# A change to a kernel

A Trainium2 kernel in Tile. Each change is traced through the code before it is run; then its result is given, and at the end why.

## The inputs

The reference program's inputs, by name, type and shape:

~~~text
L0_attn_x: float32 [16, 512, 128]
L0_attn_ln1_w: float32 [4, 128]
L0_attn_ln1_b: float32 [4, 128]
L0_attn_attn_w: float32 [4, 128, 384]
L0_attn_attn_b: float32 [4, 384]
L0_attn_aproj_w: float32 [4, 128, 128]
L0_attn_aproj_b: float32 [4, 128]
L0_attn_ln2_w: float32 [4, 128]
L0_attn_ln2_b: float32 [4, 128]
L0_attn_fc_w: float32 [4, 128, 512]
L0_attn_fc_b: float32 [4, 512]
L0_attn_mproj_w: float32 [4, 512, 128]
L0_attn_mproj_b: float32 [4, 128]
L0_ffn_router_w: float32 [8, 128]
L0_ffn_w_gate: float32 [8, 128, 256]
L0_ffn_w_up: float32 [8, 128, 256]
L0_ffn_w_down: float32 [8, 256, 128]
L1_attn_W_qkv: float32 [128, 3072]
L1_attn_W_out: float32 [1024, 128]
L1_ffn_router_weight: float32 [32, 128]
L1_ffn_router_bias: float32 [32]
L1_ffn_gate_w: float32 [32, 64, 128]
L1_ffn_up_w: float32 [32, 64, 128]
L1_ffn_down_w: float32 [32, 128, 64]
L1_ffn_shared_gate_w: float32 [128, 128]
L1_ffn_shared_up_w: float32 [128, 128]
L1_ffn_shared_down_w: float32 [128, 128]
~~~

## The kernel

This version passes the check below. Parts that the changes do not touch are left out, as marked.

~~~python
import math
from contextlib import ExitStack
import numpy as np
import concourse.bass as bass
import concourse.tile as tile
from concourse import mybir
from concourse._compat import with_exitstack
F32 = mybir.dt.float32
BF16 = mybir.dt.bfloat16
AF = mybir.ActivationFunctionType
ALU = mybir.AluOpType
AX = mybir.AxisListType
P = 128
NB = 16
S = 512
T = S // 2
NBLK = S // P
L = 4
NE0, HID0, K0 = 8, 256, 2
NE1, K1, NG, KG = 32, 4, 4, 2
NCH = 8
DH = 64
EPS = 1e-5
BIG = 1e30
MAGIC = 12582912.0
TWO_PI_BELOW = 6.283185
STEPS_M, STEPS_0, STEPS_1 = 41, 13, 21
LAG = 3
C_DHT, C_CEN, C_ID, C_TURN, C_TURN0, C_DESC, C_MEAN, C_MEAN0, C_G = 0, 128, 256, 384, 512, 640, 672, 673, 674
C_END = C_G + S
V_AB, V_FB, V_LN1W, V_LN1B, V_PB, V_LN2W, V_LN2B, V_MB, V_END = 0, 3, 7, 8, 9, 10, 11, 12, 13
W_QKV, W_PROJ, W_FC, W_MP, W_END = 0, 3, 4, 8, 12
B_Q, B_K, B_O, B_END = 0, 1, 2, 3
SWAP = [(i + 16) % 32 for i in range(32)]
@with_exitstack
def recurrent_kernel(ctx: ExitStack, tc: tile.TileContext, a, out):
    nc = tc.nc
    const = ctx.enter_context(tc.tile_pool(name="const", bufs=1))
    dram = ctx.enter_context(tc.tile_pool(name="dram", bufs=1, space=bass.MemoryType.DRAM))
    wl = ctx.enter_context(tc.tile_pool(name="wl", bufs=L))
    wf = ctx.enter_context(tc.tile_pool(name="wf", bufs=1))
    small = ctx.enter_context(tc.tile_pool(name="small", bufs=4))
    cst = const.tile([P, C_END], F32, name="cst")
    nc.sync.dma_start(cst, a["cst"])
    rw0 = const.tile([P, NE0], F32, name="rw0")
    nc.sync.dma_start(rw0, a["rw0"])
    vec = const.tile([P, L, V_END], F32, name="vec")
    nc.sync.dma_start(vec, a["vec"])
    lw = []
    for l in range(L):
        t = wl.tile([P, W_END, P], F32, tag="lw", name=f"lw{l}")
        nc.sync.dma_start(t, a["lw"][l])
        lw.append(t)
    rw1 = const.tile([P, NE1], F32, name="rw1")
    nc.sync.dma_start(rw1, a["rw1"])
    rb1 = const.tile([P, NE1], F32, name="rb1")
    nc.sync.dma_start(rb1, a["rb1"])
    msk = const.tile([P, 2 * P], F32, name="msk")
    nc.sync.dma_start(msk, a["msk"])
    idb = const.tile([P, P], BF16, name="idb")
    nc.sync.dma_start(idb, a["idb"])
    sel0 = const.tile([3 * NE0, NE0 * P], BF16, name="sel0")
    nc.sync.dma_start(sel0, a["sel0"])
    sel1 = const.tile([3 * NE1, NE1 * DH], BF16, name="sel1")
    nc.sync.dma_start(sel1, a["sel"])
    dht = cst[:, C_DHT : C_DHT + P]
    centre = cst[:, C_CEN : C_CEN + P]
    ident = cst[:, C_ID : C_ID + P]
    mean_col = cst[:, C_MEAN : C_MEAN + 1]
    basis = cst[:, C_TURN : C_TURN + P]
    basis0 = cst[:, C_TURN0 : C_TURN0 + P]
    mean_col0 = cst[:, C_MEAN0 : C_MEAN0 + 1]
    filt = cst[:, C_G : C_G + S]
    def desc(n):
        return cst[:, C_DESC + 32 - n : C_DESC + 32]
    nhalf = const.tile([P, NBLK], F32, name="nhalf")
    nc.gpsimd.memset(nhalf, -0.5)
    x1, xn1, g1 = (
        [dram.tile([P, S], F32, name=f"{n}_{b}", tag=f"{n}_{b}") for b in range(NB)] for n in ("x1", "xn1", "g1")
    )
    bias = const.tile([P, L, 10], F32, name="bias")
    turned = const.tile([P, L, 2], F32, name="turned")
    def fold(l, pa, pc, pool):
        w, v = lw[l], vec[:, l, :]
        pb = pa(f"pb{l}")
        for j in range(3):
            nc.tensor.matmul(
                pb[:, j : j + 1], lhsT=w[:, W_QKV + j, :], rhs=v[:, V_LN1B : V_LN1B + 1], start=True, stop=True
            )
        for j in range(4):
            nc.tensor.matmul(
                pb[:, 3 + j : 4 + j], lhsT=w[:, W_FC + j, :], rhs=v[:, V_LN2B : V_LN2B + 1], start=True, stop=True
            )
        for j, c in enumerate((V_PB, V_MB)):
            nc.tensor.matmul(pb[:, 8 + j : 9 + j], lhsT=basis, rhs=v[:, c : c + 1], start=True, stop=True)
        nc.vector.tensor_add(bias[:, l, :7], pb[:, :7], v[:, V_AB : V_AB + 7])
        nc.vector.tensor_copy(turned[:, l, :], pb[:, 8:10])
        nc.vector.tensor_scalar(bias[:, l, 7:], bias[:, l, :3], 1.0 / (2.0 * math.pi), 0.25, ALU.mult, ALU.add)
        for first, n, c in ((W_QKV, 3, V_LN1W), (W_FC, 4, V_LN2W)):
            blk = w[:, first : first + n, :]
            nc.vector.tensor_scalar_mul(blk, blk, v[:, c : c + 1])
            pw = pc(f"pw{l}{n}")
            nc.tensor.matmul(pw[:, : n * P], lhsT=basis0, rhs=blk.rearrange("p j m -> p (j m)"), start=True, stop=True)
            nc.vector.tensor_copy(blk.rearrange("p j m -> p (j m)"), pw[:, : n * P])
        tr = pool.tile([P, 5, P], F32, tag="wt", name=f"wt{l}")
        trf = tr.rearrange("p j m -> p (j m)")
        pt = pa(f"pt{l}")
        nc.tensor.matmul(pt[:, :P], lhsT=w[:, W_PROJ, :], rhs=dht, start=True, stop=True)
        nc.scalar.copy(trf[:, :P], pt[:, :P])
        pt = pc(f"pm{l}")
        for j in range(4):
            nc.tensor.transpose(pt[:, j * P : (j + 1) * P], w[:, W_MP + j, :], ident)
        nc.scalar.copy(trf[:, P:], pt)
        for j0, n, first in ((0, 1, W_PROJ), (1, 4, W_MP)):
            pt = pa(f"pu{l}{n}")
            for j in range(n):
                nc.tensor.matmul(pt[:, j * P : (j + 1) * P], lhsT=tr[:, j0 + j, :], rhs=basis, start=True, stop=True)
            nc.vector.tensor_copy(w[:, first : first + n, :].rearrange("p j m -> p (j m)"), pt[:, : n * P])
    def norm(src, dst, sq, bank, name, xs=None, p="e"):
        if xs is not None:
            xc = bank(f"xc_{name}")
            nc.tensor.matmul(xc, lhsT=centre, rhs=src, start=True, stop=True)
            nc.scalar.activation(sq, xc, AF.Square)
            nc.scalar.copy(xs, xc)
        else:
            nc.scalar.activation(sq, src, AF.Square)
        pv = bank(f"pv_{name}")
        n = src.shape[-1] // P
        for k in range(n):
            nc.tensor.matmul(
                pv[:, k : k + 1],
                lhsT=sq[:, k * P : (k + 1) * P],
                rhs=mean_col if xs is not None else mean_col0,
                start=True,
                stop=True,
            )
        yield
        ve = small.tile([P, NBLK], F32, tag=f"ve{p}", name=f"ve_{name}", bufs=2)
        nc.vector.tensor_scalar_add(ve[:, :n], pv[:, :n], EPS)
        rs = small.tile([P, NBLK], F32, tag=f"rs{p}", name=f"rs_{name}", bufs=2)
        nc.gpsimd.tensor_tensor(rs[:, :n], in0=ve[:, :n], in1=nhalf[:, :n], op=ALU.pow)
        bc = bank(f"bc_{name}")
        for k in range(n):
            nc.tensor.matmul(
                bc[:, k * P : (k + 1) * P],
                lhsT=rs[:, k : k + 1].to_broadcast([P, P]),
                rhs=ident,
                start=True,
                stop=True,
            )
        nc.vector.tensor_mul(dst, bc[:, : n * P], src if xs is None else xs)
        yield
    def first_max(dst, work, ng, n, name):
        m = small.tile([P, ng], F32, tag="tkm", name=f"m_{name}")
        nc.vector.tensor_reduce(m, work, axis=AX.X, op=ALU.max)
        c = small.tile([P, ng, n], F32, tag="tkc", name=f"c_{name}")
        nc.vector.tensor_tensor(c, work, m.unsqueeze(2).to_broadcast([P, ng, n]), op=ALU.is_equal)
        nc.vector.tensor_tensor(c, c, desc(n).unsqueeze(1).to_broadcast([P, ng, n]), op=ALU.mult)
        cm = small.tile([P, ng], F32, tag="tkn", name=f"cm_{name}")
        nc.vector.tensor_reduce(cm, c, axis=AX.X, op=ALU.max)
        nc.vector.tensor_tensor(dst, c, cm.unsqueeze(2).to_broadcast([P, ng, n]), op=ALU.is_equal)
        return m
    def drop(work, oh):
        nc.vector.scalar_tensor_tensor(work, in0=oh, scalar=-3.0e38, in1=work, op0=ALU.mult, op1=ALU.add)
    def top_k(mask, work, ng, n, k, name):
        first_max(mask, work, ng, n, f"{name}0")
        last = mask
        for i in range(1, k):
            drop(work, last)
            last = small.tile([P, ng, n], F32, tag="tko", name=f"oh_{name}{i}")
            first_max(last, work, ng, n, f"{name}{i}")
            nc.vector.tensor_add(mask, mask, last)
    def to_rows(gates, n, pool, bank, tag, name):
        parts = small.tile([P, NBLK, 3, n], BF16, tag=f"gp{n}", name=f"gp_{name}", bufs=2)
        nc.vector.tensor_copy(parts[:, :, 0, :], gates)
        nc.vector.tensor_sub(gates, gates, parts[:, :, 0, :])
        nc.vector.tensor_copy(parts[:, :, 1, :], gates)
        nc.vector.tensor_sub(parts[:, :, 2, :], gates, parts[:, :, 1, :])
        gt = pool.tile([3 * n, S], BF16, tag=tag, name=f"gt_{name}", bufs=2)
        pg = bank(f"pt_{name}", BF16)
        for k in range(NBLK):
            nc.tensor.transpose(
                pg[: 3 * n, k * P : (k + 1) * P], parts[:, k, :, :].rearrange("p c e -> p (c e)"), idb
            )
        nc.scalar.copy(gt, pg[: 3 * n, :])
        return gt
    def ffn0(b, pool, ps, given):
        name = f"e{b}"
        x = pool.tile([P, S], F32, tag="x", name=f"x_{name}", bufs=2)
        nc.sync.dma_start(x, a["xT"][:, b * S : (b + 1) * S])
        xn = pool.tile([P, S], F32, tag="xn", name=f"xn_{name}", bufs=2)
        sq = pool.tile([P, S], F32, tag="h", name=f"sq_{name}", bufs=3)
        xs = pool.tile([P, S], F32, tag="h", name=f"xs_{name}", bufs=3)
        yield from norm(x, xn, sq, ps["b"], name, xs)
        pz = ps["b"](f"pz_{name}")
        nc.tensor.matmul(pz, lhsT=basis, rhs=xn, start=True, stop=True)
        z = pool.tile([P, S], F32, tag="z", name=f"z_{name}", bufs=4)
        nc.scalar.copy(z, pz)
        last = small.tile([P, L, 3], F32, tag="last", name=f"last_{name}", bufs=6)
        given[b] = [z, None, last]
# ... lines 201 to 206 left out
        work = small.tile([P, NBLK, NE0], F32, tag="wk0", name=f"wk_{name}", bufs=1)
        nc.vector.tensor_copy(work, plv)
        sg = small.tile([P, NBLK, NE0], F32, tag="sg0", name=f"sg_{name}", bufs=1)
        nc.scalar.activation(sg, work, AF.Sigmoid)
        mask = small.tile([P, NBLK, NE0], F32, tag="mk0", name=f"mk_{name}", bufs=1)
        top_k(mask, work, NBLK, NE0, K0, f"{name}tk")
        yield
        nc.vector.tensor_mul(sg, sg, mask)
        den = small.tile([P, NBLK], F32, tag="den", name=f"den_{name}")
        nc.vector.tensor_reduce(den, sg, axis=AX.X, op=ALU.add)
        nc.vector.tensor_scalar_add(den, den, 1e-10)
        nc.vector.reciprocal(den, den)
        nc.vector.tensor_tensor(sg, sg, den.unsqueeze(2).to_broadcast([P, NBLK, NE0]), op=ALU.mult)
        gt = to_rows(sg, NE0, pool, ps["b"], "gt0", name)
        yield
        acc = ps["acc"](f"acc_{name}")
        for e in range(NE0):
            w = wf.tile([P, 6, P], F32, tag="ew0", name=f"w_{name}{e}", bufs=3)
            nc.sync.dma_start(w, a["ew0"][e])
            gb = ps["b"](f"gb_{name}{e}")
            nc.tensor.matmul(gb, lhsT=sel0[:, e * P : (e + 1) * P], rhs=gt, start=True, stop=True)
            xg = pool.tile([P, S], F32, tag="xg", name=f"xg_{name}{e}", bufs=2)
            nc.vector.tensor_mul(xg, gb, xn)
            for c in range(HID0 // P):
                pg = ps["g"](f"pg_{name}{e}{c}")
                nc.tensor.matmul(pg, lhsT=w[:, c, :], rhs=xn, start=True, stop=True)
                pu = ps["u"](f"pu_{name}{e}{c}")
                nc.tensor.matmul(pu, lhsT=w[:, 2 + c, :], rhs=xg, start=True, stop=True)
                h = pool.tile([P, S], F32, tag="h", name=f"h_{name}{e}{c}", bufs=3)
                nc.scalar.activation(h, pg, AF.Silu)
                nc.vector.tensor_mul(h, pu, h)
                nc.tensor.matmul(
# ... lines 239 to 241 left out
                    start=(e == 0 and c == 0),
                    stop=(e == NE0 - 1 and c == HID0 // P - 1),
                )
            yield
        g0 = pool.tile([P, S], F32, tag="g0", name=f"g0_{name}", bufs=4)
        nc.scalar.activation(g0, acc, AF.Silu)
        given[b][1] = g0
        yield
    def route1(xn, pool, bank, name):
        pl = bank(f"pl_{name}")
        for k in range(NBLK):
            nc.tensor.matmul(
                pl[:, k * NE1 : (k + 1) * NE1], lhsT=xn[:, k * P : (k + 1) * P], rhs=rw1, start=True, stop=True
            )
        shape = [P, NBLK, NE1]
        sc = small.tile(shape, F32, tag="sc1", name=f"sc_{name}", bufs=1)
        nc.scalar.activation(sc, pl[:, : NBLK * NE1].rearrange("p (k e) -> p k e", e=NE1), AF.Sigmoid)
        sfc = small.tile(shape, F32, tag="sf1", name=f"sfc_{name}", bufs=1)
        nc.vector.tensor_tensor(sfc, sc, rb1.unsqueeze(1).to_broadcast(shape), op=ALU.add)
        gv = sfc.rearrange("p k (g i) -> p (k g) i", g=NG)
        n8 = NE1 // NG
        oh = small.tile([P, NBLK * NG, n8], F32, tag="oh1", name=f"oh_{name}", bufs=1)
        m1 = first_max(oh, gv, NBLK * NG, n8, f"{name}ga")
        rest = small.tile([P, NBLK * NG, n8], F32, tag="re1", name=f"re_{name}", bufs=1)
        nc.vector.scalar_tensor_tensor(rest, in0=oh, scalar=-3.0e38, in1=gv, op0=ALU.mult, op1=ALU.add)
        gs = small.tile([P, NBLK, NG], F32, tag="gs1", name=f"gs_{name}", bufs=1)
        gsf = gs.rearrange("p k g -> p (k g)")
        nc.vector.tensor_reduce(gsf, rest, axis=AX.X, op=ALU.max)
        nc.vector.tensor_add(gsf, gsf, m1)
        yield
        gm = small.tile([P, NBLK, NG], F32, tag="gm1", name=f"gm_{name}", bufs=1)
        top_k(gm, gs, NBLK, NG, KG, f"{name}gb")
        nc.vector.tensor_tensor(
            gv, gv, gm.rearrange("p k g -> p (k g)").unsqueeze(2).to_broadcast([P, NBLK * NG, n8]), op=ALU.mult
        )
        mask = small.tile(shape, F32, tag="mk1", name=f"mk_{name}", bufs=1)
        top_k(mask, sfc, NBLK, NE1, K1, f"{name}ge")
        nc.vector.tensor_mul(sc, sc, mask)
        den = small.tile([P, NBLK], F32, tag="den", name=f"den_{name}")
        nc.vector.tensor_reduce(den, sc, axis=AX.X, op=ALU.add)
        nc.vector.tensor_scalar_add(den, den, 1e-20)
        nc.vector.reciprocal(den, den)
        nc.vector.tensor_scalar_mul(den, den, 2.5)
        nc.vector.tensor_tensor(sc, sc, den.unsqueeze(2).to_broadcast(shape), op=ALU.mult)
        gt = to_rows(sc, NE1, pool, bank, "gt1", name)
        yield
        return gt
    def ffn1(b, pool, ps):
        name = f"m{b}"
        x = pool.tile([P, S], F32, tag="x", name=f"x_{name}", bufs=2)
        nc.sync.dma_start(x, x1[b])
        xn = pool.tile([P, S], F32, tag="xm", name=f"xn_{name}", bufs=2)
        sq = pool.tile([P, S], F32, tag="h", name=f"sq_{name}", bufs=3)
        xs = pool.tile([P, S], F32, tag="h", name=f"xs_{name}", bufs=3)
        yield from norm(x, xn, sq, ps["b"], name, xs)
        nc.sync.dma_start(xn1[b], xn)
        gt = yield from route1(xn, pool, ps["b"], name)
        acc = ps["acc"](f"acc_{name}")
        for c in range(NE1 // 2 + 1):
            shared = c == NE1 // 2
            w = wf.tile([P, 3, P], F32, tag="ew1", name=f"w_{name}{c}", bufs=4)
            nc.sync.dma_start(w, a["ew1"][c])
            pg = ps["g"](f"pg_{name}{c}")
            nc.tensor.matmul(pg, lhsT=w[:, 0, :], rhs=xn, start=True, stop=True)
            pu = ps["u"](f"pu_{name}{c}")
            nc.tensor.matmul(pu, lhsT=w[:, 1, :], rhs=xn, start=True, stop=True)
            h = pool.tile([P, S], F32, tag="h", name=f"h_{name}{c}", bufs=3)
            nc.scalar.activation(h, pg, AF.Silu)
            nc.vector.tensor_mul(h, pu, h)
            if not shared:
                gb = ps["b"](f"gb_{name}{c}")
                nc.tensor.matmul(gb, lhsT=sel1[:, c * P : (c + 1) * P], rhs=gt, start=True, stop=True)
                nc.vector.tensor_mul(h, gb, h)
            nc.tensor.matmul(acc, lhsT=w[:, 2, :], rhs=h, start=(c == 0), stop=shared)
            yield
        g = pool.tile([P, S], F32, tag="x", name=f"g_{name}", bufs=2)
        nc.scalar.activation(g, acc, AF.Silu)
        nc.sync.dma_start(g1[b], g)
        yield
    def mixer_layer(l, s, big, A, filt, last, bank, pool, name, p):
        first, last = last
        w = lw[l]
        qkv = big.rearrange("p (i c) t -> p i c t", c=4)
        sq, h, z = big[:, 1, :], big[:, 9, :], big[:, 0, :]
        yield from norm(s, h, sq, bank, f"{name}a", p=p)
        raw, steps, turns = qkv[:, :, 0, :], qkv[:, :, 1, :], qkv[:, :, 3, :]
        for i in range(3):
            if i != 1:
                bq = bank(f"pq_{name}{i}")
            pq = bq[:, i % 2 * T : (i % 2 + 1) * T]
            nc.tensor.matmul(pq, lhsT=w[:, W_QKV + i, :], rhs=h, start=True, stop=True)
            nc.scalar.activation(qkv[:, i, 0, :], pq, AF.Identity, bias=bias[:, l, i : i + 1])
            nc.sync.dma_start(qkv[8:, i, 2, :], qkv[: P - 8, i, 0, :])
            nc.sync.dma_start(qkv[:8, i, 2, :], qkv[P - 8 :, i, 0, :])
            nc.scalar.activation(
                qkv[:, i, 3, :], pq, AF.Identity, bias=bias[:, l, 7 + i : 8 + i], scale=1.0 / (2.0 * math.pi)
            )
        for i, n in ((0, 2), (2, 1)):
            at = slice(i, i + n)
            d = (raw[:, at, 1:T], raw[:, at, 0 : T - 1])
            nc.gpsimd.tensor_sub(steps[:, at, 1:T], *(d if i else d[::-1]))
            if not first:
                d = (raw[:, at, 0:1], last[:, at].unsqueeze(2))
                nc.gpsimd.tensor_sub(steps[:, at, 0:1], *(d if i else d[::-1]))
        if first:
            nc.gpsimd.memset(steps[:, :, 0:1], 0.0)
            nc.gpsimd.tensor_copy(last.unsqueeze(2), raw[:, :, T - 1 : T])
        yield
        n = A[:, 0:3, :]
        nc.vector.tensor_scalar_add(n, turns, MAGIC)
        nc.vector.scalar_tensor_tensor(turns, in0=n, scalar=-MAGIC, in1=turns, op0=ALU.add, op1=ALU.subtract)
        for i in range(3):
            nc.scalar.activation(
                qkv[:, i, 3, :], qkv[:, i, 3, :], AF.Sin, scale=TWO_PI_BELOW if i == 1 else -TWO_PI_BELOW
            )
        yield
        q, k, vv = (qkv[:, i, :, :] for i in range(3))
        g = pool.tile([P, T], F32, tag=f"gm{p}", name=f"g_{name}", bufs=1)
        nc.gpsimd.tensor_mul(A[:, 3, :], q[:, 0, :], k[:, 3, :])
        for i, op in ((1, "add"), (2, "sub"), (3, "sub")):
            nc.gpsimd.tensor_mul(g, q[:, i, :], k[:, 3 - i, :])
            getattr(nc.gpsimd, f"tensor_{op}")(A[:, 3, :], A[:, 3, :], g)
        def pairs(m):
            pr = pool.tile([P, 4, T], F32, tag=f"pr{p}", name=f"pr_{name}{m}", bufs=1)
# ... lines 366 to 386 left out
        py = bank(f"py_{name}")[:, :T]
# ... lines 388 to 392 left out
        s1 = pool.tile([P, T], F32, tag=f"s{p}", name=f"s1_{name}", bufs=2)
        nc.vector.scalar_tensor_tensor(
            s1, in0=po, scalar=turned[:, l, 0:1], in1=s, op0=ALU.add, op1=ALU.add
        )
        yield
        yield from norm(s1, h, sq, bank, f"{name}b", p=p)
        hid = A
        for j in range(4):
            if j % 2 == 0:
                bf = bank(f"pf_{name}{j}")
            pf = bf[:, j % 2 * T : (j % 2 + 1) * T]
            nc.tensor.matmul(pf, lhsT=w[:, W_FC + j, :], rhs=h, start=True, stop=True)
            nc.scalar.activation(hid[:, j, :], pf, AF.Gelu, bias=bias[:, l, 3 + j : 4 + j])
        yield
        pm = bank(f"pm_{name}")[:, :T]
        for j in range(4):
            nc.tensor.matmul(pm, lhsT=w[:, W_MP + j, :], rhs=hid[:, j, :], start=(j == 0), stop=(j == 3))
        s2 = pool.tile([P, T], F32, tag=f"s{p}", name=f"s2_{name}", bufs=2)
        nc.vector.scalar_tensor_tensor(
            s2, in0=pm, scalar=turned[:, l, 1:2], in1=s1, op0=ALU.add, op1=ALU.add
        )
        yield
        return s2
    def mixer_stream(seqs, half, pool, bank, p, given):
        at = slice(half * T, (half + 1) * T)
        for b in seqs:
            name = f"f{b}h{half}"
            while b not in given:
                yield
            z, _, last = given[b]
            s = z[:, at]
            for l in range(L):
                big = pool.tile([P, 12, T], F32, tag=f"big{p}", name=f"big_{name}l{l}")
                A = pool.tile([P, 4, T], F32, tag=f"A{p}", name=f"A_{name}l{l}")
                s = yield from mixer_layer(
                    l, s, big, A, filt[:, at], (half == 0, last[:, l, :]), bank, pool, f"{name}l{l}", p
                )
            while given[b][1] is None:
                yield
            x = pool.tile([P, T], F32, tag=f"xe{p}", name=f"x_{name}", bufs=1)
            nc.sync.dma_start(x, a["xT"][:, b * S + half * T : b * S + (half + 1) * T])
            g0 = given[b][1][:, at]
            pn = bank(f"pn_{name}")[:, :T]
            nc.tensor.matmul(pn, lhsT=basis, rhs=s, start=True, stop=True)
            nc.vector.tensor_mul(g0, pn, g0)
            nc.gpsimd.tensor_add(x, x, g0)
            nc.sync.dma_start(x1[b][:, at], x)
            yield
    with (
        tc.tile_pool(name="first", bufs=1) as pool,
        tc.tile_pool(name="psum1", bufs=1, space=bass.MemoryType.PSUM) as psum,
    ):
        def banks(tag, n=1, width=S):
            return lambda name, dtype=F32: psum.tile([P, S], dtype, tag=tag, name=name, bufs=n)[:, :width]
        ps = {t: banks(t, n) for t, n in (("b", 1), ("g", 1), ("u", 1), ("acc", 1))}
        mb = [banks(f"m{p}") for p in range(4)]
        for l in range(L):
            fold(l, ps["g"], ps["u"], pool)
        given = {}
        def steps(gens):
            for g in gens:
                yield from g
        mixers = [mixer_stream(range(p % 2, NB, 2), p // 2, pool, mb[p], p, given) for p in range(4)]
        for _ in steps(ffn0(b, pool, ps, given) for b in range(2)):
            pass
        def experts():
            for b in range(2, NB + 2):
                if b < NB:
                    yield from ffn0(b, pool, ps, given)
                if b >= 4:
                    yield from ffn1(b - 4, pool, ps)
        feed, due = experts(), 0.0
        for turn in range(STEPS_M * NB // 2 + 3 * LAG):
            pair = turn // STEPS_M
            rate = ((STEPS_0 if pair < 7 else 0) + (STEPS_1 if pair else 0)) / (2 * STEPS_M)
            for p in range(4):
                if 0 <= turn - p * LAG < STEPS_M * NB // 2:
                    next(mixers[p])
                due += rate
                while due >= 1.0:
                    next(feed, None)
                    due -= 1.0
        for _ in feed:
            pass
        for _ in steps(ffn1(b, pool, ps) for b in range(NB - 2, NB)):
            pass
    aw = []
    for i in range(2):
        t = wl.tile([P, NCH // 2, B_END, P], F32, tag="lw", name=f"aw{i}")
        nc.sync.dma_start(t, a["aw"][i])
        aw.append(t)
    wv = wl.tile([P, NCH * P], F32, tag="lw", name="wv")
    nc.sync.dma_start(wv, a["wv"])
    def rope(w, xn, tabs, dst, pool, ps, name):
        pa = ps["pa"](f"pa_{name}")
        nc.tensor.matmul(pa, lhsT=w, rhs=xn, start=True, stop=True)
        t = pool.tile([P, S], F32, tag="t", name=f"t_{name}", bufs=3)
        nc.vector.stream_shuffle(t, pa, SWAP)
        nc.vector.tensor_mul(dst, pa, tabs[0])
        nc.gpsimd.tensor_mul(t, t, tabs[1])
        nc.gpsimd.tensor_add(dst, dst, t)
    def values(xn, h, pool, ps, name):
        v = pool.tile([P, NBLK, S], F32, tag="v", name=f"v_{name}{h}", bufs=2)
        for i in range(NBLK):
            pv = ps["pa"](f"pv_{name}{i}{h}")
            nc.tensor.matmul(
                pv, lhsT=xn[:, i * P : (i + 1) * P], rhs=wv[:, h * S : (h + 1) * S], start=True, stop=True
            )
            nc.scalar.copy(v[:, i, :], pv)
        return v
    def attention(b, rtab, pool, ps, name):
        xn = pool.tile([P, S], F32, tag="xn", name=f"xn_{name}", bufs=3)
        nc.sync.dma_start(xn, xn1[b])
        g = pool.tile([P, S], F32, tag="g", name=f"g_{name}", bufs=3)
        nc.sync.dma_start(g, g1[b])
        x = pool.tile([P, S], F32, tag="x", name=f"x_{name}", bufs=3)
        nc.sync.dma_start(x, x1[b])
        acc = ps["acc"](f"acc_{name}")
        for c in range(NCH):
# ... lines 512 to 515 left out
            q = pool.tile([P, S], F32, tag="q", name=f"q_{cn}", bufs=2)
            rope(w[:, B_Q, :], xn, (rtab[:, 0, :], rtab[:, 1, :]), q, pool, ps, f"{cn}q")
            k = pool.tile([P, S], F32, tag="k", name=f"k_{cn}", bufs=2)
            rope(w[:, B_K, :], xn, (rtab[:, 2, :], rtab[:, 3, :]), k, pool, ps, f"{cn}k")
            po = ps["po"](f"po_{cn}")
            for j in range(NBLK // 2):
                jn = f"{cn}j{j}"
                scs = [ps["ps"](f"sc_{jn}h{hd}") for hd in range(2)]
                pe = pool.tile([P, 2, 2, 256], F32, tag="pe", name=f"pe_{jn}", bufs=3)
                nm = small.tile([P, 2, 2], F32, tag="nm", name=f"nm_{jn}")
                sm = small.tile([P, 2, 2], F32, tag="sm", name=f"sm_{jn}")
# ... lines 527 to 568 left out
                for hd in range(2):
# ... lines 570 to 574 left out
                    pts = pool.tile([P, 4, P], F32, tag="pts", name=f"pts_{jn}h{hd}", bufs=4)
# ... lines 576 to 592 left out
            oc = pool.tile([P, S], F32, tag="oc", name=f"oc_{cn}", bufs=2)
# ... lines 594 to 598 left out
    with (
        tc.tile_pool(name="second", bufs=1) as pool,
        tc.tile_pool(name="psum2", bufs=1, space=bass.MemoryType.PSUM) as psum,
    ):
        ps = {
            tag: (lambda name, tag=tag, n=n: psum.tile([P, S], F32, tag=tag, name=name, bufs=n))
            for tag, n in (("pa", 2), ("ps", 2), ("pt", 2), ("po", 1), ("acc", 1))
        }
        rtab = pool.tile([P, 4, S], F32, name="rtab")
        nc.scalar.dma_start(rtab, a["rope"])
        for b in range(NB):
            attention(b, rtab, pool, ps, f"a{b}")
def _constants():
    import ml_dtypes
    h, d = np.arange(P) // 8, np.arange(P) % 8
    ang = 2.0 * np.pi * (np.outer(h, h) / 16.0 + np.outer(d, d) / 8.0)
    dht = np.cos(ang) + np.sin(ang)
    ks, kh, kd = np.fft.fftfreq(S), np.fft.fftfreq(16)[h], np.fft.fftfreq(8)[d]
    km = np.sqrt(ks[None, :] ** 2 + kh[:, None] ** 2 + kd[:, None] ** 2 + 1e-10)
    real = np.cos(np.arctan(np.log(km + 1e-10)))
    lam, t = np.arange(S) / S, np.arange(S) * 0.1
    mod = np.sin(t + lam) * np.cos(t - 2.0 * lam + 0.5 * lam**2)
    filt = real * (1.0 + 0.1 * mod)[None, :] / P
    cst = np.zeros((P, C_END), np.float64)
    cst[:, C_DHT : C_DHT + P] = dht
    cst[:, C_CEN : C_CEN + P] = np.eye(P) - 1.0 / P
    cst[:, C_ID : C_ID + P] = np.eye(P)
    cst[:, C_DESC : C_DESC + 32] = np.arange(32, 0, -1)
    r = np.full(P, -1.0 / np.sqrt(P))
    r[0] += 1.0
    turn = np.eye(P) - 2.0 * np.outer(r, r) / (r @ r)
    cst[:, C_TURN : C_TURN + P] = turn
    cst[:, C_TURN0 + 1 : C_TURN0 + P] = turn[:, 1:]
    cst[:, C_MEAN] = 1.0 / P
    cst[1:, C_MEAN0] = 1.0 / P
    cst[:, C_G : C_G + S] = filt
    r = np.arange(DH) % 32
    dims = np.arange(DH) // 32 * 16 + r + np.where(r < 16, 0, 16)
    inv = 1.0 / 10000.0 ** (np.arange(0, DH, 2) / DH)
    dd = np.tile(dims, 2)
    fr = inv[dd % 32][:, None] * np.arange(S)[None, :]
    sign = np.where(dd < 32, -1.0, 1.0)[:, None]
    cos, sin = np.cos(fr), np.sin(fr) * sign
    rope = np.stack([-cos / 8.0, -sin / 8.0, cos, sin], axis=1)
    i, j = np.arange(P)[:, None], np.arange(P)[None, :]
    msk = np.hstack([np.where(j >= i, 0.0, BIG), np.where(j <= i, 0.0, BIG)])
    expert = np.arange(NE1 * DH)[None, :] // DH
    sel = np.arange(3 * NE1)[:, None] % NE1 == expert
    sel0 = np.arange(3 * NE0)[:, None] % NE0 == np.arange(NE0 * P)[None, :] // P
    return {
        "cst": cst.astype(np.float32),
        "rope": rope.astype(np.float32),
        "msk": msk.astype(np.float32),
        "idb": np.eye(P).astype(ml_dtypes.bfloat16),
        "sel": sel.astype(ml_dtypes.bfloat16),
        "sel0": sel0.astype(ml_dtypes.bfloat16),
    }
def _layout(i):
    def cols(v, n):
        return v.reshape(L, n, P).transpose(0, 2, 1)
    aw = i["L0_attn_attn_w"].reshape(L, P, 16, 3, 8).transpose(0, 1, 3, 2, 4)
    ab = i["L0_attn_attn_b"].reshape(L, 16, 3, 8).transpose(0, 2, 1, 3)
    lw = np.concatenate(
        [
            aw.reshape(L, P, 3, P),
            i["L0_attn_aproj_w"].reshape(L, P, 1, P),
            i["L0_attn_fc_w"].reshape(L, P, 4, P),
            i["L0_attn_mproj_w"].reshape(L, 4, P, P).transpose(0, 2, 1, 3),
        ],
        axis=2,
    )
    vec = np.concatenate(
        [cols(ab.reshape(L, 3 * P), 3), cols(i["L0_attn_fc_b"], 4)]
        + [
            cols(i[f"L0_attn_{n}"], 1)
            for n in ("ln1_w", "ln1_b", "aproj_b", "ln2_w", "ln2_b", "mproj_b")
        ],
        axis=2,
    ).transpose(1, 0, 2)
    wqkv = i["L1_attn_W_qkv"].reshape(P, 3, NCH, 2, 2, 2, 16)
    q, k = (wqkv[:, n].transpose(0, 1, 2, 4, 3, 5) for n in range(2))
    wo = i["L1_attn_W_out"].reshape(NCH, P, P).transpose(1, 0, 2)
    pack = np.stack([p.reshape(P, NCH, P) for p in (q, k)] + [wo], axis=2)
    pack = pack.reshape(P, 2, NCH // 2, B_END, P).transpose(1, 0, 2, 3, 4)
    gate0, up0 = (i[f"L0_ffn_w_{n}"].reshape(NE0, P, 2, P) for n in ("gate", "up"))
    down0 = i["L0_ffn_w_down"].reshape(NE0, 2, P, P).transpose(0, 2, 1, 3)
    gate1, up1 = (i[f"L1_ffn_{n}_w"].reshape(NE1 // 2, P, P).transpose(0, 2, 1) for n in ("gate", "up"))
    down1 = i["L1_ffn_down_w"].transpose(0, 2, 1).reshape(NE1 // 2, P, P)
    experts = np.stack([gate1, up1, down1], axis=2).reshape(NE1 // 2, P, 3 * P)
    shared = np.concatenate([i[f"L1_ffn_shared_{n}_w"].T for n in ("gate", "up", "down")], axis=1)[None]
    return {
        "xT": i["L0_attn_x"].reshape(NB * S, P).T,
        "lw": lw,
        "vec": vec,
        "aw": pack,
        "wv": i["L1_attn_W_qkv"][:, 2 * NCH * P :],
        "rw0": i["L0_ffn_router_w"].T,
        "ew0": np.stack([gate0, up0, down0], axis=2).reshape(NE0, P, 6 * P),
        "rw1": i["L1_ffn_router_weight"].T,
        "rb1": np.broadcast_to(i["L1_ffn_router_bias"], (P, NE1)),
        "ew1": np.concatenate([experts, shared]),
    }
def kernel(**inputs):
# ... lines 702 to 706 left out
    aps = {
        k: nc.dram_tensor(f"in_{k}", v.shape, mybir.dt.from_np(v.dtype), kind="ExternalInput").ap()
        for k, v in arrays.items()
    }
    out = nc.dram_tensor("out_T", (P, NB * S), F32, kind="ExternalOutput").ap()
# ... lines 712 to 716 left out
~~~

## The check

Each version is built for the chip and then run in the instruction-level simulator with its race detector on. The run must end, and the outputs must be finite and agree with the reference within bounds. A version can fail by a data race, a semaphore race, a deadlock, NaN or inf, wrong values, a read of memory that it has not written, or a refusal by the build. The simulator fills memory that was never written with NaN and refuses most reads of bytes that still belong to an earlier tile. Tile gives a tile its slot at its first write; tiles of one tag take their slots in the order in which the code first writes them, while other ready work may be reordered; a deadlock over slots is found when the kernel is built.

## Change 1, to the kernel above

~~~diff
--- before.py
+++ after.py
@@ -6,7 +6,6 @@
 from concourse import mybir
 from concourse._compat import with_exitstack
 F32 = mybir.dt.float32
-BF16 = mybir.dt.bfloat16
 AF = mybir.ActivationFunctionType
 ALU = mybir.AluOpType
 AX = mybir.AxisListType
@@ -24,9 +23,11 @@
 BIG = 1e30
 MAGIC = 12582912.0
 TWO_PI_BELOW = 6.283185
-STEPS_M, STEPS_0, STEPS_1 = 41, 13, 21
-LAG = 3
-C_DHT, C_CEN, C_ID, C_TURN, C_TURN0, C_DESC, C_MEAN, C_MEAN0, C_G = 0, 128, 256, 384, 512, 640, 672, 673, 674
+STEPS_M, STEPS_0, STEPS_1 = 41, 9, 18
+LAG = 8
+C_DHT, C_CEN, C_ID, C_TURN, C_TURN0, C_LAST, C_DESC, C_MEAN, C_MEAN0, C_G = (
+    *range(0, 768, 128), 768, 800, 801, 802
+)
 C_END = C_G + S
 V_AB, V_FB, V_LN1W, V_LN1B, V_PB, V_LN2W, V_LN2B, V_MB, V_END = 0, 3, 7, 8, 9, 10, 11, 12, 13
 W_QKV, W_PROJ, W_FC, W_MP, W_END = 0, 3, 4, 8, 12
@@ -57,12 +58,6 @@
     nc.sync.dma_start(rb1, a["rb1"])
     msk = const.tile([P, 2 * P], F32, name="msk")
     nc.sync.dma_start(msk, a["msk"])
-    idb = const.tile([P, P], BF16, name="idb")
-    nc.sync.dma_start(idb, a["idb"])
-    sel0 = const.tile([3 * NE0, NE0 * P], BF16, name="sel0")
-    nc.sync.dma_start(sel0, a["sel0"])
-    sel1 = const.tile([3 * NE1, NE1 * DH], BF16, name="sel1")
-    nc.sync.dma_start(sel1, a["sel"])
     dht = cst[:, C_DHT : C_DHT + P]
     centre = cst[:, C_CEN : C_CEN + P]
     ident = cst[:, C_ID : C_ID + P]
@@ -70,6 +65,7 @@
     basis = cst[:, C_TURN : C_TURN + P]
     basis0 = cst[:, C_TURN0 : C_TURN0 + P]
     mean_col0 = cst[:, C_MEAN0 : C_MEAN0 + 1]
+    last_row = cst[:, C_LAST : C_LAST + P]
     filt = cst[:, C_G : C_G + S]
     def desc(n):
         return cst[:, C_DESC + 32 - n : C_DESC + 32]
@@ -78,10 +74,17 @@
     x1, xn1, g1 = (
         [dram.tile([P, S], F32, name=f"{n}_{b}", tag=f"{n}_{b}") for b in range(NB)] for n in ("x1", "xn1", "g1")
     )
-    bias = const.tile([P, L, 10], F32, name="bias")
+    gd0 = [dram.tile([NE0, S], F32, name=f"gd0_{b}", tag=f"gd0_{b}") for b in range(NB)]
+    gd1 = [dram.tile([NE1, S], F32, name=f"gd1_{b}", tag=f"gd1_{b}") for b in range(NB)]
     turned = const.tile([P, L, 2], F32, name="turned")
+    quarter = const.tile([P, 1], F32, name="quarter")
+    nc.gpsimd.memset(quarter, 0.25)
+    normed = [const.tile([P, T], F32, name=f"normed{p}") for p in range(4)]
+    for t in normed:
+        nc.gpsimd.memset(t, 1.0)
     def fold(l, pa, pc, pool):
         w, v = lw[l], vec[:, l, :]
+        tr = pool.tile([P, 12, T], F32, tag=f"big{l}", name=f"wt{l}").rearrange("p a b -> p (a b)")
         pb = pa(f"pb{l}")
         for j in range(3):
             nc.tensor.matmul(
@@ -93,28 +96,36 @@
             )
         for j, c in enumerate((V_PB, V_MB)):
             nc.tensor.matmul(pb[:, 8 + j : 9 + j], lhsT=basis, rhs=v[:, c : c + 1], start=True, stop=True)
-        nc.vector.tensor_add(bias[:, l, :7], pb[:, :7], v[:, V_AB : V_AB + 7])
+        bias = small.tile([P, 7], F32, tag="bias", name=f"bias{l}")
+        nc.vector.tensor_add(bias, pb[:, :7], v[:, V_AB : V_AB + 7])
         nc.vector.tensor_copy(turned[:, l, :], pb[:, 8:10])
-        nc.vector.tensor_scalar(bias[:, l, 7:], bias[:, l, :3], 1.0 / (2.0 * math.pi), 0.25, ALU.mult, ALU.add)
-        for first, n, c in ((W_QKV, 3, V_LN1W), (W_FC, 4, V_LN2W)):
-            blk = w[:, first : first + n, :]
+        for first, at, n, c in ((W_QKV, 0, 3, V_LN1W), (W_FC, 3, 4, V_LN2W)):
+            blk = w[:, first : first + n, :].rearrange("p j m -> p (j m)")
             nc.vector.tensor_scalar_mul(blk, blk, v[:, c : c + 1])
+            diag = tr[:, at * P : (at + n) * P]
+            for j in range(n):
+                nc.vector.tensor_scalar_mul(diag[:, j * P : (j + 1) * P], ident, bias[:, at + j : at + j + 1])
             pw = pc(f"pw{l}{n}")
-            nc.tensor.matmul(pw[:, : n * P], lhsT=basis0, rhs=blk.rearrange("p j m -> p (j m)"), start=True, stop=True)
-            nc.vector.tensor_copy(blk.rearrange("p j m -> p (j m)"), pw[:, : n * P])
-        tr = pool.tile([P, 5, P], F32, tag="wt", name=f"wt{l}")
-        trf = tr.rearrange("p j m -> p (j m)")
+            nc.tensor.matmul(pw[:, : n * P], lhsT=basis0, rhs=blk, start=True, stop=False)
+            nc.tensor.matmul(pw[:, : n * P], lhsT=last_row, rhs=diag, start=False, stop=True)
+            nc.vector.tensor_copy(blk, pw[:, : n * P])
         pt = pa(f"pt{l}")
         nc.tensor.matmul(pt[:, :P], lhsT=w[:, W_PROJ, :], rhs=dht, start=True, stop=True)
-        nc.scalar.copy(trf[:, :P], pt[:, :P])
+        nc.scalar.copy(tr[:, 7 * P : 8 * P], pt[:, :P])
         pt = pc(f"pm{l}")
         for j in range(4):
             nc.tensor.transpose(pt[:, j * P : (j + 1) * P], w[:, W_MP + j, :], ident)
-        nc.scalar.copy(trf[:, P:], pt)
-        for j0, n, first in ((0, 1, W_PROJ), (1, 4, W_MP)):
+        nc.scalar.copy(tr[:, 8 * P : 12 * P], pt)
+        for j0, n, first in ((7, 1, W_PROJ), (8, 4, W_MP)):
             pt = pa(f"pu{l}{n}")
             for j in range(n):
-                nc.tensor.matmul(pt[:, j * P : (j + 1) * P], lhsT=tr[:, j0 + j, :], rhs=basis, start=True, stop=True)
+                nc.tensor.matmul(
+                    pt[:, j * P : (j + 1) * P],
+                    lhsT=tr[:, (j0 + j) * P : (j0 + j + 1) * P],
+                    rhs=basis,
+                    start=True,
+                    stop=True,
+                )
             nc.vector.tensor_copy(w[:, first : first + n, :].rearrange("p j m -> p (j m)"), pt[:, : n * P])
     def norm(src, dst, sq, bank, name, xs=None, p="e"):
         if xs is not None:
@@ -148,7 +159,10 @@
                 start=True,
                 stop=True,
             )
-        nc.vector.tensor_mul(dst, bc[:, : n * P], src if xs is None else xs)
+        if xs is not None:
+            nc.vector.tensor_mul(dst, bc[:, : n * P], xs)
+        else:
+            nc.vector.tensor_mul(dst[: P - 1], bc[: P - 1, : n * P], src[: P - 1])
         yield
     def first_max(dst, work, ng, n, name):
         m = small.tile([P, ng], F32, tag="tkm", name=f"m_{name}")
@@ -170,21 +184,14 @@
             last = small.tile([P, ng, n], F32, tag="tko", name=f"oh_{name}{i}")
             first_max(last, work, ng, n, f"{name}{i}")
             nc.vector.tensor_add(mask, mask, last)
-    def to_rows(gates, n, pool, bank, tag, name):
-        parts = small.tile([P, NBLK, 3, n], BF16, tag=f"gp{n}", name=f"gp_{name}", bufs=2)
-        nc.vector.tensor_copy(parts[:, :, 0, :], gates)
-        nc.vector.tensor_sub(gates, gates, parts[:, :, 0, :])
-        nc.vector.tensor_copy(parts[:, :, 1, :], gates)
-        nc.vector.tensor_sub(parts[:, :, 2, :], gates, parts[:, :, 1, :])
-        gt = pool.tile([3 * n, S], BF16, tag=tag, name=f"gt_{name}", bufs=2)
-        pg = bank(f"pt_{name}", BF16)
+    def to_rows(gates, n, gd, pool, bank, name):
+        pg = bank(f"pt_{name}")
         for k in range(NBLK):
-            nc.tensor.transpose(
-                pg[: 3 * n, k * P : (k + 1) * P], parts[:, k, :, :].rearrange("p c e -> p (c e)"), idb
-            )
-        nc.scalar.copy(gt, pg[: 3 * n, :])
-        return gt
-    def ffn0(b, pool, ps, given):
+            nc.tensor.transpose(pg[:n, k * P : (k + 1) * P], gates[:, k, :], ident)
+        gt = pool.tile([n, S], F32, tag=f"gt{n}", name=f"gt_{name}", bufs=1)
+        nc.scalar.copy(gt, pg[:n, :])
+        nc.sync.dma_start(gd, gt)
+    def prep0(b, pool, ps, given, kept):
         name = f"e{b}"
         x = pool.tile([P, S], F32, tag="x", name=f"x_{name}", bufs=2)
         nc.sync.dma_start(x, a["xT"][:, b * S : (b + 1) * S])
@@ -217,14 +224,17 @@
         nc.vector.tensor_scalar_add(den, den, 1e-10)
         nc.vector.reciprocal(den, den)
         nc.vector.tensor_tensor(sg, sg, den.unsqueeze(2).to_broadcast([P, NBLK, NE0]), op=ALU.mult)
-        gt = to_rows(sg, NE0, pool, ps["b"], "gt0", name)
-        yield
+        to_rows(sg, NE0, gd0[b], pool, ps["b"], name)
+        yield
+        kept[0, b] = xn
+    def loop0(b, pool, ps, given, kept):
+        name, xn = f"e{b}", kept.pop((0, b))
         acc = ps["acc"](f"acc_{name}")
         for e in range(NE0):
             w = wf.tile([P, 6, P], F32, tag="ew0", name=f"w_{name}{e}", bufs=3)
             nc.sync.dma_start(w, a["ew0"][e])
-            gb = ps["b"](f"gb_{name}{e}")
-            nc.tensor.matmul(gb, lhsT=sel0[:, e * P : (e + 1) * P], rhs=gt, start=True, stop=True)
+            gb = wf.tile([P, S], F32, tag="gb", name=f"gb_{name}{e}", bufs=3)
+            nc.sync.dma_start(gb, gd0[b][e : e + 1, :].to_broadcast([P, S]))
             xg = pool.tile([P, S], F32, tag="xg", name=f"xg_{name}{e}", bufs=2)
             nc.vector.tensor_mul(xg, gb, xn)
             for c in range(HID0 // P):
@@ -247,7 +257,7 @@
         nc.scalar.activation(g0, acc, AF.Silu)
         given[b][1] = g0
         yield
-    def route1(xn, pool, bank, name):
+    def route1(b, xn, pool, bank, name):
         pl = bank(f"pl_{name}")
         for k in range(NBLK):
             nc.tensor.matmul(
@@ -283,11 +293,12 @@
         nc.vector.reciprocal(den, den)
         nc.vector.tensor_scalar_mul(den, den, 2.5)
         nc.vector.tensor_tensor(sc, sc, den.unsqueeze(2).to_broadcast(shape), op=ALU.mult)
-        gt = to_rows(sc, NE1, pool, bank, "gt1", name)
-        yield
-        return gt
-    def ffn1(b, pool, ps):
+        to_rows(sc, NE1, gd1[b], pool, bank, name)
+        yield
+    def prep1(b, pool, ps, written, kept):
         name = f"m{b}"
+        while written[b] < 2:
+            yield
         x = pool.tile([P, S], F32, tag="x", name=f"x_{name}", bufs=2)
         nc.sync.dma_start(x, x1[b])
         xn = pool.tile([P, S], F32, tag="xm", name=f"xn_{name}", bufs=2)
@@ -295,7 +306,10 @@
         xs = pool.tile([P, S], F32, tag="h", name=f"xs_{name}", bufs=3)
         yield from norm(x, xn, sq, ps["b"], name, xs)
         nc.sync.dma_start(xn1[b], xn)
-        gt = yield from route1(xn, pool, ps["b"], name)
+        yield from route1(b, xn, pool, ps["b"], name)
+        kept[1, b] = xn
+    def loop1(b, pool, ps, kept):
+        name, xn = f"m{b}", kept.pop((1, b))
         acc = ps["acc"](f"acc_{name}")
         for c in range(NE1 // 2 + 1):
             shared = c == NE1 // 2
@@ -309,8 +323,11 @@
             nc.scalar.activation(h, pg, AF.Silu)
             nc.vector.tensor_mul(h, pu, h)
             if not shared:
-                gb = ps["b"](f"gb_{name}{c}")
-                nc.tensor.matmul(gb, lhsT=sel1[:, c * P : (c + 1) * P], rhs=gt, start=True, stop=True)
+                gb = wf.tile([P, S], F32, tag="gb", name=f"gb_{name}{c}", bufs=3)
+                for i in range(2):
+                    nc.sync.dma_start(
+                        gb[i * DH : (i + 1) * DH, :], gd1[b][2 * c + i : 2 * c + i + 1, :].to_broadcast([DH, S])
+                    )
                 nc.vector.tensor_mul(h, gb, h)
             nc.tensor.matmul(acc, lhsT=w[:, 2, :], rhs=h, start=(c == 0), stop=shared)
             yield
@@ -322,20 +339,18 @@
         first, last = last
         w = lw[l]
         qkv = big.rearrange("p (i c) t -> p i c t", c=4)
-        sq, h, z = big[:, 1, :], big[:, 9, :], big[:, 0, :]
+        sq, h, z = big[:, 1, :], normed[p], big[:, 0, :]
         yield from norm(s, h, sq, bank, f"{name}a", p=p)
         raw, steps, turns = qkv[:, :, 0, :], qkv[:, :, 1, :], qkv[:, :, 3, :]
+        pq = bank(f"pq_{name}")
         for i in range(3):
-            if i != 1:
-                bq = bank(f"pq_{name}{i}")
-            pq = bq[:, i % 2 * T : (i % 2 + 1) * T]
-            nc.tensor.matmul(pq, lhsT=w[:, W_QKV + i, :], rhs=h, start=True, stop=True)
-            nc.scalar.activation(qkv[:, i, 0, :], pq, AF.Identity, bias=bias[:, l, i : i + 1])
+            nc.tensor.matmul(pq[:, i * T : (i + 1) * T], lhsT=w[:, W_QKV + i, :], rhs=h, start=True, stop=True)
+        pq = pq[:, : 3 * T].rearrange("p (i t) -> p i t", t=T)
+        nc.scalar.copy(raw, pq)
+        for i in range(3):
             nc.sync.dma_start(qkv[8:, i, 2, :], qkv[: P - 8, i, 0, :])
             nc.sync.dma_start(qkv[:8, i, 2, :], qkv[P - 8 :, i, 0, :])
-            nc.scalar.activation(
-                qkv[:, i, 3, :], pq, AF.Identity, bias=bias[:, l, 7 + i : 8 + i], scale=1.0 / (2.0 * math.pi)
-            )
+        nc.scalar.activation(turns, pq, AF.Identity, bias=quarter, scale=1.0 / (2.0 * math.pi))
         for i, n in ((0, 2), (2, 1)):
             at = slice(i, i + n)
             d = (raw[:, at, 1:T], raw[:, at, 0 : T - 1])
@@ -350,10 +365,8 @@
         n = A[:, 0:3, :]
         nc.vector.tensor_scalar_add(n, turns, MAGIC)
         nc.vector.scalar_tensor_tensor(turns, in0=n, scalar=-MAGIC, in1=turns, op0=ALU.add, op1=ALU.subtract)
-        for i in range(3):
-            nc.scalar.activation(
-                qkv[:, i, 3, :], qkv[:, i, 3, :], AF.Sin, scale=TWO_PI_BELOW if i == 1 else -TWO_PI_BELOW
-            )
+        for at, scale in ((slice(0, 3, 2), -TWO_PI_BELOW), (slice(1, 2), TWO_PI_BELOW)):
+            nc.scalar.activation(turns[:, at, :], turns[:, at, :], AF.Sin, scale=scale)
         yield
         q, k, vv = (qkv[:, i, :, :] for i in range(3))
         g = pool.tile([P, T], F32, tag=f"gm{p}", name=f"g_{name}", bufs=1)
@@ -397,12 +410,10 @@
         yield
         yield from norm(s1, h, sq, bank, f"{name}b", p=p)
         hid = A
+        pf = bank(f"pf_{name}")
         for j in range(4):
-            if j % 2 == 0:
-                bf = bank(f"pf_{name}{j}")
-            pf = bf[:, j % 2 * T : (j % 2 + 1) * T]
-            nc.tensor.matmul(pf, lhsT=w[:, W_FC + j, :], rhs=h, start=True, stop=True)
-            nc.scalar.activation(hid[:, j, :], pf, AF.Gelu, bias=bias[:, l, 3 + j : 4 + j])
+            nc.tensor.matmul(pf[:, j * T : (j + 1) * T], lhsT=w[:, W_FC + j, :], rhs=h, start=True, stop=True)
+        nc.scalar.activation(hid, pf.rearrange("p (j t) -> p j t", t=T), AF.Gelu)
         yield
         pm = bank(f"pm_{name}")[:, :T]
         for j in range(4):
@@ -413,7 +424,7 @@
         )
         yield
         return s2
-    def mixer_stream(seqs, half, pool, bank, p, given):
+    def mixer_stream(seqs, half, pool, bank, p, given, written):
         at = slice(half * T, (half + 1) * T)
         for b in seqs:
             name = f"f{b}h{half}"
@@ -437,31 +448,42 @@
             nc.vector.tensor_mul(g0, pn, g0)
             nc.gpsimd.tensor_add(x, x, g0)
             nc.sync.dma_start(x1[b][:, at], x)
+            written[b] += 1
             yield
     with (
         tc.tile_pool(name="first", bufs=1) as pool,
         tc.tile_pool(name="psum1", bufs=1, space=bass.MemoryType.PSUM) as psum,
     ):
         def banks(tag, n=1, width=S):
-            return lambda name, dtype=F32: psum.tile([P, S], dtype, tag=tag, name=name, bufs=n)[:, :width]
+            return lambda name: psum.tile([P, width], F32, tag=tag, name=name, bufs=n)
         ps = {t: banks(t, n) for t, n in (("b", 1), ("g", 1), ("u", 1), ("acc", 1))}
-        mb = [banks(f"m{p}") for p in range(4)]
+        mb = [banks(f"m{p // 2}", 1, 2 * S) for p in range(4)]
         for l in range(L):
             fold(l, ps["g"], ps["u"], pool)
-        given = {}
-        def steps(gens):
-            for g in gens:
-                yield from g
-        mixers = [mixer_stream(range(p % 2, NB, 2), p // 2, pool, mb[p], p, given) for p in range(4)]
-        for _ in steps(ffn0(b, pool, ps, given) for b in range(2)):
-            pass
+        given, written = {}, [0] * NB
+        mixers = [mixer_stream(range(p % 2, NB, 2), p // 2, pool, mb[p], p, given, written) for p in range(4)]
+        kept = {}
+        jobs = [(0, 0), (0, 1), (0, 2), (0, 3)]
+        for b in range(4, NB + 4):
+            jobs += ([(0, b)] if b < NB else []) + [(1, b - 4)]
+        def prep(job):
+            if job[0]:
+                yield from prep1(job[1], pool, ps, written, kept)
+            else:
+                yield from prep0(job[1], pool, ps, given, kept)
         def experts():
-            for b in range(2, NB + 2):
-                if b < NB:
-                    yield from ffn0(b, pool, ps, given)
-                if b >= 4:
-                    yield from ffn1(b - 4, pool, ps)
+            for _ in prep(jobs[0]):
+                pass
+            for i, (kind, b) in enumerate(jobs):
+                before = prep(jobs[i + 1]) if i + 1 < len(jobs) else iter(())
+                for _ in loop1(b, pool, ps, kept) if kind else loop0(b, pool, ps, given, kept):
+                    next(before, None)
+                    yield
+                for _ in before:
+                    yield
         feed, due = experts(), 0.0
+        for _ in range(2 * STEPS_0):
+            next(feed)
         for turn in range(STEPS_M * NB // 2 + 3 * LAG):
             pair = turn // STEPS_M
             rate = ((STEPS_0 if pair < 7 else 0) + (STEPS_1 if pair else 0)) / (2 * STEPS_M)
@@ -473,8 +495,6 @@
                     next(feed, None)
                     due -= 1.0
         for _ in feed:
-            pass
-        for _ in steps(ffn1(b, pool, ps) for b in range(NB - 2, NB)):
             pass
     aw = []
     for i in range(2):
@@ -609,7 +629,6 @@
         for b in range(NB):
             attention(b, rtab, pool, ps, f"a{b}")
 def _constants():
-    import ml_dtypes
     h, d = np.arange(P) // 8, np.arange(P) % 8
     ang = 2.0 * np.pi * (np.outer(h, h) / 16.0 + np.outer(d, d) / 8.0)
     dht = np.cos(ang) + np.sin(ang)
@@ -625,12 +644,13 @@
     cst[:, C_ID : C_ID + P] = np.eye(P)
     cst[:, C_DESC : C_DESC + 32] = np.arange(32, 0, -1)
     r = np.full(P, -1.0 / np.sqrt(P))
-    r[0] += 1.0
+    r[P - 1] += 1.0
     turn = np.eye(P) - 2.0 * np.outer(r, r) / (r @ r)
     cst[:, C_TURN : C_TURN + P] = turn
-    cst[:, C_TURN0 + 1 : C_TURN0 + P] = turn[:, 1:]
+    cst[:, C_TURN0 : C_TURN0 + P - 1] = turn[:, :-1]
+    cst[:, C_LAST + P - 1] = 1.0
     cst[:, C_MEAN] = 1.0 / P
-    cst[1:, C_MEAN0] = 1.0 / P
+    cst[:-1, C_MEAN0] = 1.0 / P
     cst[:, C_G : C_G + S] = filt
     r = np.arange(DH) % 32
     dims = np.arange(DH) // 32 * 16 + r + np.where(r < 16, 0, 16)
@@ -642,16 +662,10 @@
     rope = np.stack([-cos / 8.0, -sin / 8.0, cos, sin], axis=1)
     i, j = np.arange(P)[:, None], np.arange(P)[None, :]
     msk = np.hstack([np.where(j >= i, 0.0, BIG), np.where(j <= i, 0.0, BIG)])
-    expert = np.arange(NE1 * DH)[None, :] // DH
-    sel = np.arange(3 * NE1)[:, None] % NE1 == expert
-    sel0 = np.arange(3 * NE0)[:, None] % NE0 == np.arange(NE0 * P)[None, :] // P
     return {
         "cst": cst.astype(np.float32),
         "rope": rope.astype(np.float32),
         "msk": msk.astype(np.float32),
-        "idb": np.eye(P).astype(ml_dtypes.bfloat16),
-        "sel": sel.astype(ml_dtypes.bfloat16),
-        "sel0": sel0.astype(ml_dtypes.bfloat16),
     }
 def _layout(i):
     def cols(v, n):
~~~

### Trace

1. The hunks in order.
- `BF16` goes. `STEPS_0, STEPS_1` become 9 and 18, `LAG` becomes 8, and `C_LAST` enters the `cst` columns.
- `idb`, `sel0` and `sel1` go; `last_row`, `gd0`/`gd1` (DRAM), `quarter` and four `normed` tiles arrive.
- `fold` puts biases into row 127 of the weights through `diag`; its scratch uses tag `big{l}`.
- `norm` writes only 127 rows in its mixer form.
- `to_rows` sends fp32 gates to DRAM; `gb` (3 bufs, `wf`) is filled by broadcast DMA.
- `ffn0`/`ffn1` split into `prep` and `loop`; `written` and `kept` order them.
- The mixer batches its ACT work over 3T and 4T columns; `banks` gains a width, and streams share tags `m0` and `m1`.
- The schedule interleaves the next `prep` with the current loop. Constants move the mean to row 127.

2. Constants. `range(0, 768, 128)` gives 0, 128, 256, 384, 512, 640, so C_LAST covers 640..767, C_DESC 768..799, C_MEAN 800, C_MEAN0 801 and C_G 802. No columns overlap. `r[P - 1] += 1.0` makes the Householder reflection send the mean direction to row 127. `cst[:-1, C_MEAN0]` and the zeroed last column of `basis0` use the same row.

3. Does the folded bias have the right value? `basis0` has column 127 zero, so the first matmul leaves row 127 of `pw` at 0. `cst[:, C_LAST + P - 1] = 1.0` makes column 127 of `last_row` all ones, so the second matmul adds the column sums of `diag`, which are `bias[:, at + j]` laid along columns. Rows 0..126 gain 0. Flags are start then accumulate, on the same columns of one bank, as the Trainium skill's PSUM page requires. Row 127 of the operand must then be 1: `nc.gpsimd.memset(t, 1.0)` writes all 128 rows of `normed[p]`, and `dst[: P - 1]` leaves row 127 alone. Lines 366 to 386 and 388 to 392 are unseen; no printed line writes row 127 again.

4. `fold` scratch. The `big` tile holds 3072 columns; `diag` uses 0..383 and 384..895, the projection 896..1023, the four transposes 1024..1535. All are written before being read. Its tag matches `mixer_layer`'s shape, and `fold` finishes earlier in the code.

5. PSUM. Tags b, g, u, acc take 4 banks. `banks(f"m{p // 2}", 1, 2 * S)` yields tags m0 and m1, each [128, 1024] fp32, 4 KiB or 2 banks. That makes exactly 8 banks. Matmuls of 256 columns start at 0, 256, 512, 768, so none crosses column 512. ACT reads two banks at once; the skill's advanced page allows multi-bank reads in one instruction. Unprinted users of `bank` cannot be checked for width.

6. Streams 0 and 1 now share one buffer and interleave. Can a slot cycle arise? Stream 0 writes `pv`, yields; stream 1's tile X1 waits for `pv`'s release. That release is `tensor_scalar_add(ve...)`, needing only `pv`. Next, stream 0's `bc` waits on X1, whose reader needs only stream 1's chain. With one buffer per stream before, no tile's last reader could depend on that stream's next tile; readers depend on no other stream's m-tile of the same pair. `last` flows from m0 to m1 only. `pn` waits for `g0`, whose loop stands earlier in the code. No cycle follows.

7. Do the generators meet their counts? Each mixer gets 328 `next` calls, 8 × 41, so one wasted wait yield would leave the last sequence unfinished, and `prep1` would then spin for ever in the build. Loop 0 yields 8 + 1 = 9, loop 1 yields 17 + 1 = 18. `prep0` shows 4 yields; 5 calls finish it within 9. The 18 initial calls complete loops 0 and 1 with `prep0(2)`: given[0], given[1] have `g0`, and given[2] exists before turn 0.

8. Pair 0 supplies 18 calls: loops 2 and 3, with preps 3 and 4. Stream 0 starts sequence 2 at turn 41 and needs its `g0` at turn 81; both are present. Pair 1 supplies 54. `prep1(0)` waits for `written[0] == 2`, when stream 2 finishes at turn 16 + 40 = 56. From turn 41 at about 1.32 calls a turn, that spends about 24 calls where 9 were planned, a lag of about 15. Stream 0 starts sequence 4 at turn 82, which is given; `g0` 4 was written near turn 48, and 5 near turn 80.

9. Does the lag grow? In pair 2, loop 6 starts near turn 93 and `written[2]` completes at 97, adding one or two calls. In pair 3, loop 8 starts near turn 136 and the wait ends near 138, inside the nine calls. It levels near 17. In pair 6 loop 15 ends near call 53 of 54, around turn 286, against a need at turn 327 + 8. No mixer yield is wasted, and the mixers finish by turn 351. The suspected endless wait does not occur.

10. Slots with interleaved preps. `xn` has 2 buffers: loop b and prep b+1. `h` has 3: `sq` is freed by the `pv` matmuls, `xs` by the multiply after `bc`, which needs bank b, no longer used by the loops. `z` 4 waits only on layer-0 readers of `z` 0, and `g0` 4 on sequence 0's final reads by streams 0 and 2; neither depends on the waiting write.

11. Gates. Fp32 transposes with `ident` put [n, 128] blocks in `pg`; ACT copies them to `gt`, DMA writes `gd0[b]`, and a later DMA broadcasts row e. The skill's DMA page says one queue does not order these; both name the same Tile DRAM tile, so Tile places the semaphore wait. For level 1, rows 2c and 2c+1 fill partitions 0..63 and 64..127, the mapping of the old `sel`. `kept` is set when the prep is exhausted, and `for _ in before` guarantees that before the pop.

12. Mixer batching. `pq` holds x + bias, so `turns` = pq/2π + 0.25 equals the former expression; the sine signs stay. `raw` is written before the rolled DMAs. `steps` still gets columns 1..T−1 and column 0.

13. Space. Removed are `idb`, both selectors, `bias`, `wt`, bf16 gate buffers; added are `normed` 4096 B, `gb` 6144 B, fp32 `gt` 4096 B, `last_row` 512 B. In the first phase this is about level; in the second about 2 KiB is added, and the total cannot be formed from the printed lines.

14. Weighing. The riskiest new access is the gate read back from DRAM, closed by the tracked `gd0`/`gd1` tiles. The schedule's zero slack in mixer calls is closed by the counts in steps 7 to 9. What stays open is the unseen use of `bank` and `h` in `mixer_layer`. The forecast is a pass.

Verdict before the run: it passes the check (chance of passing: 77 in 100).

### Result

The version passed the check.

## Why change 1 passed

A near version produced NaN or inf:

~~~text
NonfiniteError: x1_0_91 has 32768 nan elements, 50%
~~~

From that version to this one:

~~~diff
--- before.py
+++ after.py
@@ -296,6 +296,8 @@
         to_rows(sc, NE1, gd1[b], pool, bank, name)
         yield
-    def prep1(b, pool, ps, kept):
+    def prep1(b, pool, ps, written, kept):
         name = f"m{b}"
+        while written[b] < 2:
+            yield
         x = pool.tile([P, S], F32, tag="x", name=f"x_{name}", bufs=2)
         nc.sync.dma_start(x, x1[b])
@@ -423,5 +425,5 @@
         yield
         return s2
-    def mixer_stream(seqs, half, pool, bank, p, given):
+    def mixer_stream(seqs, half, pool, bank, p, given, written):
         at = slice(half * T, (half + 1) * T)
         for b in seqs:
@@ -447,4 +449,5 @@
             nc.gpsimd.tensor_add(x, x, g0)
             nc.sync.dma_start(x1[b][:, at], x)
+            written[b] += 1
             yield
     with (
@@ -458,6 +461,6 @@
         for l in range(L):
             fold(l, ps["g"], ps["u"], pool)
-        given = {}
-        mixers = [mixer_stream(range(p % 2, NB, 2), p // 2, pool, mb[p], p, given) for p in range(4)]
+        given, written = {}, [0] * NB
+        mixers = [mixer_stream(range(p % 2, NB, 2), p // 2, pool, mb[p], p, given, written) for p in range(4)]
         kept = {}
         jobs = [(0, 0), (0, 1), (0, 2), (0, 3)]
@@ -466,5 +469,5 @@
         def prep(job):
             if job[0]:
-                yield from prep1(job[1], pool, ps, kept)
+                yield from prep1(job[1], pool, ps, written, kept)
             else:
                 yield from prep0(job[1], pool, ps, given, kept)
@@ -478,5 +481,5 @@
                     yield
                 for _ in before:
-                    pass
+                    yield
         feed, due = experts(), 0.0
         for _ in range(2 * STEPS_0):
~~~

The most fragile point is `nc.sync.dma_start(x, x1[b])` in `prep1`. Preps are now traced during the preceding loop, so this read can be traced before the mixers trace their x1 writes. Tile derives dependencies from accesses already traced, so a later write cannot feed it. That rule comes from the code's tracing order and the message.

`prep1(0)` is first stepped with loop 4, at turn 41. Stream 0 traces its half at turn 40; stream 2 starts at turn 2 × 8 = 16 and traces the other at turn 56. `while written[b] < 2:` holds the read back, and `written[b] += 1` follows each write. The final `for _ in before:` must `yield`, because a drain with `pass` would spin without advancing any mixer.

The near version lacks the gate. Its message fits: 128 × 256 = 32768 elements are half of [128, 512], the half not yet written in `x1_0`. The message does not name the reader; of the loads of `x1` in the printed code, only the one in `prep1(0)` is traced before that half is written.

The starting kernel has the same load. There `ffn1(0)` followed the 13 steps of `ffn0(4)`, reaching the load at turn 49, while LAG = 3 put stream 2's write at turn 46.

On a chip. No chip run of this version is shown, and a pass in the simulator leaves that open.

The trace in hindsight. The forecast was right. Step 8 comes closest to deciding it: it puts the gate's opening at turn 56 and the prep's start at turn 41. It counts the gate only as a schedule cost, about 24 calls instead of 9, and does not say that it keeps `x1` from being read half unwritten. Step 11 uses `for _ in before` only for `kept`. Step 14 names "the gate read back from DRAM" as riskiest; the near run broke at x1 instead.

Two details are false, and neither changes the forecast. Step 1 says that `banks` gains a width, but `banks` already had `width=S`; the change makes `width` the shape of the tile. Step 9 lets the gate add one or two calls in pair 2 and the lag level near 17. By the printed rates, `prep1(2)` waits through five calls and reaches its last yield four calls later, which just fills the nine calls of loop 6, so nothing is added: the lag stays at 15 and loop 15 ends at call 51 of pair 6, not 53. The other recounts agree: 328 calls, 18 and 54 feed calls, 8 banks. The pass settles the slot cycles of steps 6 and 10, the endless wait of step 9 and the space of step 13. The remarks on `bank` users and row 127 rested on left-out lines.

To carry over. When a generator schedule moves a load of a DRAM tile earlier, compare the turn at which each part's write is traced with the turn of the load, and find the gate that holds the load back. Check too that every loop draining a gated generator whose gate may still be closed yields, so that the writers can advance.
